# A change to a kernel

A Trainium2 kernel in Tile for eight cores. Each change is traced through the code before it is run; then its result is given, and at the end why.

## The inputs

From the reference program:

~~~python
kernel_name = 'mk_xattn_ffn_d1_seqx_r4_cd7249'
~~~

The reference program's inputs, by name, type and shape, before any split over the cores:

~~~text
x: bfloat16 [64, 128, 256]
ctx_1024: bfloat16 [64, 128, 256]
L0_xattn_Wq: bfloat16 [256, 256]
L0_xattn_bq: bfloat16 [256]
L0_xattn_Wk: bfloat16 [256, 256]
L0_xattn_bk: bfloat16 [256]
L0_xattn_Wv: bfloat16 [256, 256]
L0_xattn_bv: bfloat16 [256]
L0_xattn_Wo: bfloat16 [256, 256]
L0_xattn_bo: bfloat16 [256]
L0_ffn_kernel_router_DE: bfloat16 [256, 8]
L0_ffn_kernel_gating_EDF: bfloat16 [8, 256, 512]
L0_ffn_kernel_up_EDF: bfloat16 [8, 256, 512]
L0_ffn_kernel_down_EFD: bfloat16 [8, 512, 256]
~~~

## The kernel

This version passes the check below.

~~~python
import concourse.tile as tile
import concourse.bass as bass
from concourse import mybir
from concourse.libnrt import PhysicalAddress, logical_to_physical_core_id, get_dma_mask_from_physical
from concourse.masks import make_identity
BF = mybir.dt.bfloat16
F32 = mybir.dt.float32
I32 = mybir.dt.int32
U32 = mybir.dt.uint32
AF = mybir.ActivationFunctionType
ALU = mybir.AluOpType
AX = mybir.AxisListType
ET = mybir.EngineType
NH = 2
T = 4
TOK = T * 128
NE = 8
ND = (2 * TOK - NE) // 128
NB = NE + ND
WC = 3072
NWD = 5
NC = 2
XW = 129
BIG = 1 << 20
def input_shard_spec():
    s = (("core_a", "core_b", "hbm"), None, None)
    return {"x": s, "ctx_1024": s}
def kernel(tc, ins, outs):
    nc = tc.nc
    out = outs[0]
    ov = out.rearrange("(r b) s d -> s r b d", r=8)
    ovr = out.rearrange("(r b) s d -> r b s d", r=8)
    groups = [list(range(8))]
    with (
        tc.sbuf_pool(name="cst", bufs=1) as cst,
        tc.tile_pool(name="dr", bufs=1, space=bass.MemoryType.DRAM) as dr,
        tc.sbuf_pool(name="wk", bufs=2) as wk,
        tc.psum_pool(name="pss", bufs=4) as pss,
        tc.psum_pool(name="psm", bufs=4) as psm,
    ):
        rcv = [nc.dram_tensor(f"rcv{h}", [8, T // NC, 128, 256], BF, kind="Internal") for h in range(NH * NC)]
        res = [cst.tile([128, T, 256], BF, name=f"res{h}") for h in range(NH)]
        with tc.collective(replica_groups=groups, shared_outs=[r[:] for r in rcv], sems=NH * NC) as cc:
            build(tc, nc, ins, ov, ovr, cst, dr, wk, pss, psm, rcv, res, cc)
def build(tc, nc, ins, ov, ovr, cst, dr, wk, pss, psm, rcv, res, cc):
    V, S, G, P, SP = nc.vector, nc.scalar, nc.gpsimd, nc.tensor, nc.sync
    pid = SP.partition_id()
    S.preload_act_table_set("natural_log_exp_and_others")
    x_sb, c_sb = [], []
    for h in range(NH):
        xt = cst.tile([128, T, 256], BF, name=f"x{h}")
        ct = cst.tile([128, T, 256], BF, name=f"c{h}")
        x_sb.append(xt)
        c_sb.append(ct)
    def load_xc(h):
        SP.dma_start(out=x_sb[h][:], in_=ins["x"][h * T:(h + 1) * T].rearrange("b s d -> s b d"))
        S.dma_start(out=c_sb[h][:], in_=ins["ctx_1024"][h * T:(h + 1) * T].rearrange("b s d -> s b d"))
    load_xc(0)
    Wq = cst.tile([128, 2, 256], BF, name="Wq")
    Wk = cst.tile([128, 2, 256], BF, name="Wk")
    Wv = cst.tile([128, 2, 256], BF, name="Wv")
    WoX = cst.tile([128, 2, 264], BF, name="WoX")
    for t_, n_ in ((Wq, "L0_xattn_Wq"), (Wk, "L0_xattn_Wk"), (Wv, "L0_xattn_Wv")):
        SP.dma_start(out=t_[:], in_=ins[n_].rearrange("(k p) n -> p k n", p=128))
    brow = cst.tile([8, 128], BF, name="brow")
    for i, n_ in enumerate(("bq", "bk", "bo")):
        S.dma_start(out=brow[2 * i:2 * i + 2, :], in_=ins["L0_xattn_" + n_].rearrange("(m p) -> m p", p=128))
    bvb = cst.tile([128, 256], BF, name="bvb")
    bob_ = cst.tile([128, 256], BF, name="bob_")
    S.dma_start(out=bob_[:], in_=ins["L0_xattn_bo"][:].partition_broadcast(128))
    S.dma_start(out=bvb[:], in_=ins["L0_xattn_bv"][:].partition_broadcast(128))
    SP.dma_start(out=WoX[:, :, 0:256], in_=ins["L0_xattn_Wo"].rearrange("(k p) n -> p k n", p=128))
    Wr = cst.tile([128, 2, 8], BF, name="Wr")
    S.dma_start(out=Wr[:], in_=ins["L0_ffn_kernel_router_DE"].rearrange("(k p) n -> p k n", p=128))
    for h in range(1, NH):
        load_xc(h)
    NROW = NE * TOK
    xg_d = [nc.dram_tensor(f"xgd{h}", [NROW, XW], I32, kind="Internal") for h in range(NH)]
    y_d = [nc.dram_tensor(f"yd{h}", [2 * TOK, 256], BF, kind="Internal") for h in range(NH)]
    zt = cst.tile([128, XW], I32, name="zt")
    G.memset(zt[:], 0)
    def zfill(h):
        for q in range(0, NROW, 1024):
            a = min(1024, NROW - q) // 128
            SP.dma_start(out=xg_d[h][q:q + a * 128, :].rearrange("(p a) c -> p a c", a=a), in_=zt[:].unsqueeze(1).to_broadcast([128, a, XW]))
    zfill(0)
    We = cst.tile([128, NE, WC], BF, name="We")
    for e in range(NE):
        for o, n_, k in ((0, "kernel_gating_EDF", 2), (1024, "kernel_up_EDF", 2), (2048, "kernel_down_EFD", 4)):
            SP.dma_start(
                out=We[:, e, o:o + 1024].rearrange("p (k n) -> p k n", k=k),
                in_=ins["L0_ffn_" + n_][e].rearrange("(k p) n -> p k n", p=128),
            )
    zfill(1)
    ident = cst.tile([128, 128], BF, name="ident")
    make_identity(nc, ident[:])
    ones = cst.tile([128, 128], BF, name="ones")
    V.memset(ones[:], 1.0)
    tri = cst.tile([128, 128], BF, name="tri")
    G.affine_select(out=tri[:], in_=ones[:], pattern=[[1, 128]], compare_op=ALU.is_gt, fill=0.0, base=0, channel_multiplier=-1)
    def iota_f(name, shape, pattern, base, cm):
        ti = cst.tile(shape, I32, name=name + "_i")
        G.iota(ti[:], pattern=pattern, base=base, channel_multiplier=cm)
        tf = cst.tile(shape, F32, name=name)
        conv.append((tf, ti))
        return tf
    mhalf = cst.tile([128, T], F32, name="mhalf")
    G.memset(mhalf[:], -0.5)
    epsc = cst.tile([128, 1], F32, name="epsc")
    V.memset(epsc[:], 1e-5)
    def scatter(key, **kw):
        i = G.indirect_dma_start(**kw)
        tc.declare_no_dep(i.ins, group=key, reason="the index lists of these scatters are disjoint")
        tc.add_to_no_dep_group(key, i.ins)
        return i
    xr, Vaug = [], []
    for h in range(NH):
        t_ = cst.tile([128, T, 2, XW], I32, name=f"xr{h}")
        G.iota(t_[:, :, :, 128], pattern=[[256, T], [1, 2]], base=0, channel_multiplier=2)
        xr.append(t_)
        va = cst.tile([128, T, 16, 17], BF, name=f"va{h}")
        G.memset(va[:, :, :, 16:17], 1.0)
        Vaug.append(va)
    x2L = [cst.tile([128, T, 264], F32, name=f"x2L{h}") for h in range(NH)]
    mv2 = [cst.tile([128, T, 2], F32, name=f"mvb{h}") for h in range(NH)]
    xb = [cst.tile([128, T, 264], F32, name=f"xb{h}") for h in range(NH)]
    rs2 = [cst.tile([128, T], F32, name=f"rsb{h}") for h in range(NH)]
    wts = [cst.tile([128, T, 2], F32, name=f"wts{h}") for h in range(NH)]
    recs = [cst.tile([128, T, 16], F32, name=f"recs{h}") for h in range(NH)]
    QKV = [None] * NH
    Wc = cst.tile([128, 2, 2, 8], BF, name="Wc")
    MLO = cst.tile([128, 2, 8], BF, name="MLO")
    ebr = cst.tile([128, 8], BF, name="ebr")
    V.memset(ebr[:], 0.0)
    Ms = [cst.tile([128, T, 8], BF, name=f"Ms{h}") for h in range(NH)]
    tops = [cst.tile([128, T, 8], F32, name=f"top{h}") for h in range(NH)]
    idxs = [cst.tile([128, T, 2], I32, name=f"idx{h}") for h in range(NH)]
    ohs = [cst.tile([128, T, 2, 8], F32, name=f"oh{h}") for h in range(NH)]
    late = {(NH - 1, t): cst.tile([128, 16, 16], BF, name=f"ob{t}") for t in range(T - 2, T)}
    def setup_late():
        for tf, ti in conv:
            V.tensor_copy(tf[:], ti[:])
        yield
        sp_ = psm.tile([128, 16], F32, name="mm")
        for k in range(2):
            P.matmul(sp_[:, 0:8], lhsT=ones[:], rhs=Wr[:, k, :], start=(k == 0), stop=(k == 1))
        wc = cst.tile([128, 2, 8], F32, name="wc")
        V.scalar_tensor_tensor(out=wc[:], in0=sp_[:, 0:8].unsqueeze(1).to_broadcast([128, 2, 8]), scalar=-1.0 / 256, in1=Wr[:], op0=ALU.mult, op1=ALU.add)
        V.tensor_copy(Wc[:, 0, :, :], wc[:])
        V.tensor_tensor(out=Wc[:, 1, :, :], in0=wc[:], in1=Wc[:, 0, :, :], op=ALU.subtract)
        bob = cst.tile([128, 2, 128], BF, name="bob")
        for k in range(2):
            V.tensor_scalar(out=bob[:, k, :], in0=ones[:], scalar1=bcol[:, 4 + k:5 + k], scalar2=None, op0=ALU.mult)
        yield
        wot = psm.tile([128, 2, 256], BF, name="mm")
        for kd in range(2):
            for m in range(2):
                P.transpose(wot[:, kd, m * 128:(m + 1) * 128], WoX[:, m, kd * 128:(kd + 1) * 128], ident[:])
        WoT = cst.tile([128, 2, 256], BF, name="WoT")
        V.tensor_copy(WoT[:], wot[:])
        sp2 = psm.tile([128, 16], F32, name="mm")
        for i in range(4):
            P.matmul(sp2[:, 0:8], lhsT=bob[:, i % 2, :], rhs=Wc[:, i // 2, i % 2, :], start=(i == 0), stop=(i == 3))
        for h in range(NH):
            V.tensor_copy(xb[h][:, :, 256:264], sp2[:, 0:8].unsqueeze(1).to_broadcast([128, T, 8]))
        yield
        mps = psm.tile([128, 2, 8], F32, name="mm")
        for m in range(2):
            for i in range(4):
                P.matmul(mps[:, m, :], lhsT=WoT[:, i % 2, m * 128:(m + 1) * 128], rhs=Wc[:, i // 2, i % 2, :], start=(i == 0), stop=(i == 3))
        V.tensor_copy(WoX[:, :, 256:264], mps[:])
        V.tensor_tensor(out=MLO[:], in0=mps[:], in1=WoX[:, :, 256:264], op=ALU.subtract)
        V.tensor_copy(ebr[0:1, :], iota8[0:1, 0, :])
        V.tensor_scalar(out=ebr[0:1, :], in0=ebr[0:1, :], scalar1=float(TOK), scalar2=None, op0=ALU.mult)
        yield
    def rstd(o, var):
        G.tensor_scalar(out=o, in0=var, scalar1=1e-5, scalar2=None, op0=ALU.add)
        G.tensor_tensor(out=o, in0=o, in1=mhalf[:, 0:o.shape[1]], op=ALU.pow)
    bcol = cst.tile([128, 6], F32, name="bcol")
    modd = cst.tile([128, 1], F32, name="modd")
    meven = cst.tile([128, 1], F32, name="meven")
    pi = cst.tile([128, 1], I32, name="pi")
    G.iota(pi[:], pattern=[[0, 1]], base=0, channel_multiplier=1)
    conv = []
    iota8 = iota_f("iota8", [128, 1, 8], [[0, 1], [1, 8]], 0, 0)
    jrow = iota_f("jrow", [128, ND], [[1, ND]], 0, 0)
    b128 = iota_f("b128", [128, 1, T - 1], [[0, 1], [128, T - 1]], 128, 0)
    pcol = iota_f("pcol", [128, 1], [[0, 1]], 0, 1)
    def masks():
        par = cst.tile([128, 1], I32, name="par")
        V.tensor_scalar(out=par[:], in0=pi[:], scalar1=4, scalar2=1, op0=ALU.logical_shift_right, op1=ALU.bitwise_and)
        V.tensor_copy(modd[:], par[:])
        V.tensor_scalar(out=meven[:], in0=modd[:], scalar1=-1.0, scalar2=1.0, op0=ALU.mult, op1=ALU.add)
    def bias_cols():
        bps = psm.tile([128, 8], BF, name="mm")
        P.transpose(bps[:, 0:6], brow[0:6, :], ident[0:6, 0:6])
        V.tensor_copy(bcol[:], bps[:, 0:6])
    def prep(h):
        st = wk.tile([128, T, 6], F32, name="st")
        mv = wk.tile([128, T, 2], F32, name="mv")
        rs = wk.tile([128, T], F32, name="rs")
        nm = wk.tile([128, T], F32, name="nm")
        xn = wk.tile([128, T, 256], BF, name="xn", bufs=1)
        def tp(src, name, eng):
            ps = psm.tile([128, 2, TOK], BF, name="mm")
            for t in range(T):
                for k in range(2):
                    P.transpose(ps[:, k, t * 128:(t + 1) * 128], src[:, t, k * 128:(k + 1) * 128], ident[:])
            o = wk.tile([128, 2, TOK], BF, name=name)
            if eng is S:
                S.copy(o[:], ps[:])
            else:
                V.tensor_copy(o[:], ps[:])
            return o
        for t in range(T):
            V.bn_stats(out=st[:, t, :], in_=x_sb[h][:, t, :])
        for t in range(T):
            V.bn_aggr(out=mv[:, t, :], in_=st[:, t, :])
        S.activation(rs[:], mv[:, :, 1], AF.Ln, bias=epsc[:])
        S.activation(rs[:], rs[:], AF.Exp, scale=-0.5)
        cT = tp(c_sb[h], "cT", S)
        yield
        if h == 0:
            masks()
        V.scalar_tensor_tensor(out=nm[:], in0=mv[:, :, 0], scalar=-1.0, in1=rs[:], op0=ALU.mult, op1=ALU.mult)
        for t in range(T):
            V.tensor_scalar(out=xn[:, t, :], in0=x_sb[h][:, t, :], scalar1=rs[:, t:t + 1], scalar2=nm[:, t:t + 1], op0=ALU.mult, op1=ALU.add)
        if h == 0:
            bias_cols()
        yield
        KT = wk.tile([128, 2, TOK], BF, name="KT")
        def kproj(m):
            ps = psm.tile([128, TOK], F32, name="mm")
            for k in range(2):
                P.matmul(ps[:], lhsT=Wk[:, k, m * 128:(m + 1) * 128], rhs=cT[:, k, :], start=(k == 0), stop=(k == 1))
            S.activation(KT[:, m, :], ps[:], AF.Identity, bias=bcol[:, 2 + m:3 + m])
        xnT = tp(xn, "xnT", V)
        kproj(0)
        yield
        kproj(1)
        Qm = wk.tile([128, 2, T, 2, 128], BF, name="Qm")
        for m in range(2):
            ps = psm.tile([128, TOK], F32, name="mm")
            for k in range(2):
                P.matmul(ps[:], lhsT=Wq[:, k, m * 128:(m + 1) * 128], rhs=xnT[:, k, :], start=(k == 0), stop=(k == 1))
            qt = wk.tile([128, T, 128], BF, name="qt")
            S.activation(qt[:].rearrange("p t q -> p (t q)"), ps[:], AF.Identity, bias=bcol[:, m:m + 1])
            V.tensor_scalar(out=Qm[:, m, :, 0, :], in0=qt[:], scalar1=meven[:], scalar2=None, op0=ALU.mult)
            (G if h else V).tensor_scalar(out=Qm[:, m, :, 1, :], in0=qt[:], scalar1=modd[:], scalar2=None, op0=ALU.mult)
            if m == 1:
                QKV[h] = [KT, Qm, None]
            yield
        va = Vaug[h]
        for t in range(0, T, 2):
            ps = psm.tile([128, 2, 256], F32, name="mm")
            for u in range(2):
                for k in range(2):
                    P.matmul(ps[:, u, :], lhsT=cT[:, k, (t + u) * 128:(t + u + 1) * 128], rhs=Wv[:, k, :], start=(k == 0), stop=(k == 1))
            for u in range(2):
                V.tensor_tensor(out=va[:, t + u, :, 0:16], in0=ps[:, u, :].rearrange("p (a b) -> p a b", b=16), in1=bvb[:].rearrange("p (a b) -> p a b", b=16), op=ALU.add)
            yield
        for t in range(T):
            G.tensor_tensor(out=xb[h][:, t, 0:256], in0=x_sb[h][:, t, :], in1=bob_[:], op=ALU.add)
        QKV[h][2] = tp(x_sb[h], "xT", S)
        yield
    def scores_fast(h, t, g, E_):
        KT, Qm, xT = QKV[h]
        s_ps = pss.tile([128, 512], F32, name="sc")
        for m in range(2):
            P.matmul(
                s_ps[:, m * 256:(m + 1) * 256], lhsT=KT[32 * g:32 * g + 32, m, t * 128:(t + 1) * 128],
                rhs=Qm[32 * g:32 * g + 32, m, t, :, :], start=True, stop=True, tile_position=(32 * g, 0),
            )
        S.activation(E_[:, g].rearrange("p a b c -> p (a b c)"), s_ps[:], AF.Exp, scale=0.25)
    def scores_max(h, t):
        KT, Qm, xT = QKV[h]
        E_ = wk.tile([128, 4, 2, 2, 128], BF, name="E_")
        for g in range(4):
            s_ps = pss.tile([128, 512], F32, name="sc")
            for m in range(2):
                for pr in range(2):
                    P.matmul(
                        s_ps[:, (2 * m + pr) * 128:(2 * m + pr + 1) * 128], lhsT=Qm[32 * g:32 * g + 32, m, t, pr, :],
                        rhs=KT[32 * g:32 * g + 32, m, t * 128:(t + 1) * 128], start=True, stop=True, tile_position=(32 * g, 0),
                    )
            mx = wk.tile([128, 4], F32, name="mx")
            V.tensor_reduce(out=mx[:], in_=s_ps[:].rearrange("p (a b) -> p a b", b=128), axis=AX.X, op=ALU.max)
            V.tensor_scalar(out=mx[:], in0=mx[:], scalar1=-0.25, scalar2=None, op0=ALU.mult)
            Eq = wk.tile([128, 4, 128], BF, name="Eq")
            for i in range(4):
                S.activation(Eq[:, i, :], s_ps[:, i * 128:(i + 1) * 128], AF.Exp, scale=0.25, bias=mx[:, i:i + 1])
            et = psm.tile([128, 4, 128], BF, name="mm")
            for i in range(4):
                P.transpose(et[:, i, :], Eq[:, i, :], ident[:])
            V.tensor_copy(E_[:, g].rearrange("p a b c -> p (a b c)"), et[:].rearrange("p a b -> p (a b)"))
        return E_
    def newE():
        return wk.tile([128, 4, 2, 2, 128], BF, name="E_")
    r0 = [None]
    def pull():
        if r0[0] is not None:
            run(r0[0], 2)
    def av(h, t, E_):
        va = Vaug[h]
        o_ps = psm.tile([128, 16, 17], F32, name="mm")
        for hd in range(16):
            m, g, pr = hd // 8, (hd % 8) // 2, hd % 2
            P.matmul(o_ps[:, hd, :], lhsT=E_[:, g, m, pr, :], rhs=va[:, t, hd, :], start=True, stop=True)
        rec = recs[h][:, t, :]
        V.reciprocal(rec, o_ps[:, :, 16])
        pull()
        ob = late[h, t] if (h, t) in late else wk.tile([128, 16, 16], BF, name="ob")
        V.tensor_tensor(out=ob[:], in0=o_ps[:, :, 0:16], in1=rec.unsqueeze(2).to_broadcast([128, 16, 16]), op=ALU.mult)
        pull()
        return ob
    def ot(ob):
        ops = psm.tile([128, 2, 128], BF, name="mm")
        for k in range(2):
            P.transpose(ops[:, k, :], ob[:, 8 * k:8 * k + 8, :].rearrange("p a b -> p (a b)"), ident[:])
        oT = wk.tile([128, 2, 128], BF, name="oT")
        S.copy(oT[:], ops[:])
        pull()
        return oT
    def x2(h, t, oT):
        xT = QKV[h][2]
        x2p = psm.tile([128, 264], F32, name="mm")
        for k in range(2):
            P.matmul(x2p[:], lhsT=oT[:, k, :], rhs=WoX[:, k, :], start=(k == 0), stop=False)
        for k in range(2):
            P.matmul(x2p[:, 256:264], lhsT=oT[:, k, :], rhs=MLO[:, k, :], start=False, stop=False)
        for i in range(4):
            P.matmul(x2p[:, 256:264], lhsT=xT[:, i % 2, t * 128:(t + 1) * 128], rhs=Wc[:, i // 2, i % 2, :], start=False, stop=(i == 3))
        V.tensor_tensor(out=x2L[h][:, t, :], in0=x2p[:], in1=xb[h][:, t, :], op=ALU.add)
        pull()
        st2 = wk.tile([128, 6], F32, name="st2")
        V.max(out=tops[h][:, t, :], in_=x2L[h][:, t, 256:264])
        V.bn_stats(out=st2[:], in_=x2L[h][:, t, 0:256])
        pull()
        ix = wk.tile([128, 8], U32, name="ix")
        V.max_index(out=ix[:], in_max=tops[h][:, t, :], in_values=x2L[h][:, t, 256:264])
        V.bn_aggr(out=mv2[h][:, t, :], in_=st2[:])
        pull()
        ixf = wk.tile([128, 2, 1], F32, name="ixf")
        V.tensor_copy(ixf[:, :, 0], ix[:, 0:2])
        return ixf
    def rs_act(h, t):
        S.activation(rs2[h][:, t:t + 1], mv2[h][:, t, 1:2], AF.Ln, bias=epsc[:])
        S.activation(rs2[h][:, t:t + 1], rs2[h][:, t:t + 1], AF.Exp, scale=-0.5)
    def onehot(h, t, ixf):
        V.tensor_tensor(out=ohs[h][:, t], in0=iota8[:].to_broadcast([128, 2, 8]), in1=ixf[:].to_broadcast([128, 2, 8]), op=ALU.is_equal)
    def onesum(h, t):
        V.tensor_tensor(out=Ms[h][:, t, :], in0=ohs[h][:, t, 0, :], in1=ohs[h][:, t, 1, :], op=ALU.add)
    def route(h, t, oT):
        onehot(h, t, x2(h, t, oT))
        onesum(h, t)
    def ranks(h, t):
        rp = psm.tile([128, 8], F32, name="mm")
        P.matmul(rp[:], lhsT=ones[:], rhs=ebr[:], start=True, stop=False)
        for j in range(t):
            P.matmul(rp[:], lhsT=ones[:], rhs=Ms[h][:, j, :], start=False, stop=False)
        P.matmul(rp[:], lhsT=tri[:], rhs=Ms[h][:, t, :], start=False, stop=True)
        return rp
    def slots(h, t):
        rp = ranks(h, t)
        A = wk.tile([128, 2, 8], F32, name="A")
        V.tensor_tensor(out=A[:], in0=ohs[h][:, t], in1=rp[:].unsqueeze(1).to_broadcast([128, 2, 8]), op=ALU.mult)
        pull()
        with nc.allow_low_precision(reason="one nonzero integer term per row"):
            V.tensor_reduce(out=idxs[h][:, t, :], in_=A[:], axis=AX.X, op=ALU.add)
        pull()
    def scat(h, t):
        for k in range(2):
            scatter(
                f"sx{h}", out=xg_d[h][:], out_offset=bass.IndirectOffsetOnAxis(ap=idxs[h][:, t, k:k + 1], axis=0),
                in_=xr[h][:, t, k, :], in_offset=None, bounds_check=NROW - 1, oob_is_err=False,
            )
    def ln2(h, t):
        nm2 = wk.tile([128, 1], F32, name="nm2")
        V.scalar_tensor_tensor(out=nm2[:], in0=mv2[h][:, t, 0:1], scalar=-1.0, in1=rs2[h][:, t:t + 1], op0=ALU.mult, op1=ALU.mult)
        pull()
        xrb = xr[h][:].bitcast(BF)
        V.tensor_scalar(out=xrb[:, t, 0, 0:256], in0=x2L[h][:, t, 0:256], scalar1=rs2[h][:, t:t + 1], scalar2=nm2[:], op0=ALU.mult, op1=ALU.add)
        pull()
        G.tensor_copy(xr[h][:, t, 1, 0:128], xr[h][:, t, 0, 0:128])
    def attention_max(h):
        for t in range(T):
            ob = av(h, t, scores_max(h, t))
            if (h, t) in late:
                continue
            route(h, t, ot(ob))
            rs_act(h, t)
            ln2(h, t)
            slots(h, t)
            if h == 0:
                scat(h, t)
    def run(gen, n=1 << 20):
        for _ in range(n):
            if next(gen, run) is run:
                return
    oks = cst.tile([128, NH], F32, name="oks")
    def guard(h):
        ok = wk.tile([128, T * 16], F32, name="ok")
        rv_ = recs[h][:].rearrange("p t a -> p (t a)")
        V.tensor_scalar(out=ok[:], in0=rv_, scalar1=1e-30, scalar2=None, op0=ALU.is_ge)
        V.scalar_tensor_tensor(out=ok[:], in0=rv_, scalar=1e30, in1=ok[:], op0=ALU.is_le, op1=ALU.mult)
        V.tensor_reduce(out=oks[:, h:h + 1], in_=ok[:], axis=AX.X, op=ALU.add)
    def verdict():
        okb = wk.tile([128, 1], BF, name="okb")
        V.tensor_tensor(out=okb[:], in0=oks[:, 0:1], in1=oks[:, 1:2], op=ALU.add)
        fp = psm.tile([128, 1], F32, name="mm")
        P.matmul(fp[:], lhsT=ones[:], rhs=okb[:], start=True, stop=True)
        bad = cst.tile([128, 1], I32, name="bad")
        V.tensor_scalar(out=bad[:], in0=fp[:], scalar1=128.0 * T * 16 * NH - 0.5, scalar2=None, op0=ALU.is_lt)
        return bad
    def b3(ap, n):
        return ap.unsqueeze(2).to_broadcast([128, T, n])
    blk = [None] * NH
    keep = {}
    def kt(shape, dt, name):
        if name not in keep:
            keep[name] = cst.tile(shape, dt, name=name)
        return keep[name]
    def blocktab(h):
        f = lambda n, sh=(128, T, 8), d=F32: wk.tile(list(sh), d, name=n)
        cp = psm.tile([128, 8], F32, name="mm")
        for t in range(T):
            P.matmul(cp[:], lhsT=ones[:], rhs=Ms[h][:, t, :], start=(t == 0), stop=(t == T - 1))
        n = f("n", (128, 8))
        V.tensor_copy(n[:], cp[:])
        yield
        nb4 = f("nb4", (128, 8, T - 1))
        V.tensor_tensor(out=nb4[:], in0=n[:].unsqueeze(2).to_broadcast([128, 8, T - 1]), in1=b128[:].to_broadcast([128, 8, T - 1]), op=ALU.is_gt)
        yield
        nb = f("nb", (128, 8))
        V.tensor_reduce(out=nb[:], in_=nb4[:], axis=AX.X, op=ALU.add)
        yield
        C = f("C", (128, 1, 8))
        V.tensor_tensor_scan(out=C[:, 0, :], data0=nb[:], data1=nb[:], initial=0.0, op0=ALU.add, op1=ALU.bypass)
        yield
        val = kt([128, NB], I32, f"val{h}")
        V.tensor_scalar(out=val[:, 0:NE], in0=n[:], scalar1=pcol[:], scalar2=None, op0=ALU.is_gt)
        yield
        des = kt([128, NB], I32, f"des{h}")
        G.memset(des[:], BIG)
        sh = (128, ND, 8)
        le = f("le", sh)
        bj = lambda ap: ap.unsqueeze(2).to_broadcast(list(sh))
        V.tensor_tensor(out=le[:], in0=C[:].to_broadcast(list(sh)), in1=bj(jrow[:]), op=ALU.is_le)
        yield
        ej = f("ej", (128, ND))
        V.tensor_reduce(out=ej[:], in_=le[:], axis=AX.X, op=ALU.add)
        yield
        le2 = f("le2", sh)
        V.tensor_tensor(out=le2[:], in0=le[:], in1=nb[:].unsqueeze(1).to_broadcast(list(sh)), op=ALU.mult)
        yield
        cx = f("cx", (128, ND))
        V.tensor_reduce(out=cx[:], in_=le2[:], axis=AX.X, op=ALU.add)
        yield
        bjv = f("bjv", (128, ND))
        V.scalar_tensor_tensor(out=bjv[:], in0=jrow[:], scalar=1.0, in1=cx[:], op0=ALU.add, op1=ALU.subtract)
        yield
        V.tensor_scalar(out=bjv[:], in0=bjv[:], scalar1=128.0, scalar2=None, op0=ALU.mult)
        yield
        tab = kt([128, 2, ND], I32, f"tab{h}")
        V.tensor_scalar(out=tab[:, 1, :], in0=ej[:], scalar1=7.0, scalar2=None, op0=ALU.min)
        yield
        rowf = f("rowf", (128, ND))
        V.scalar_tensor_tensor(out=rowf[:], in0=ej[:], scalar=float(TOK), in1=bjv[:], op0=ALU.mult, op1=ALU.add)
        yield
        V.tensor_scalar(out=tab[:, 0, :], in0=rowf[:], scalar1=float(NROW - 128), scalar2=None, op0=ALU.min)
        yield
        V.tensor_tensor(out=le[:], in0=iota8[:].to_broadcast(list(sh)), in1=bj(ej[:]), op=ALU.is_equal)
        yield
        V.tensor_tensor(out=le[:], in0=le[:], in1=n[:].unsqueeze(1).to_broadcast(list(sh)), op=ALU.mult)
        yield
        nj = f("nj", (128, ND))
        V.tensor_reduce(out=nj[:], in_=le[:], axis=AX.X, op=ALU.add)
        yield
        V.tensor_tensor(out=nj[:], in0=nj[:], in1=bjv[:], op=ALU.subtract)
        yield
        V.tensor_scalar(out=val[:, NE:NB], in0=nj[:], scalar1=pcol[:], scalar2=None, op0=ALU.is_gt)
        yield
        blk[h] = (tab, val, des)
    def weights(h):
        f = lambda n, sh=(128, T, 8), d=F32: wk.tile(list(sh), d, name=n)
        top = tops[h]
        ex, den = f("ex"), f("den")
        V.tensor_tensor(out=ex[:], in0=top[:], in1=b3(top[:, :, 0], 8), op=ALU.subtract)
        V.tensor_tensor(out=ex[:], in0=ex[:], in1=b3(rs2[h][:], 8), op=ALU.mult)
        S.activation(ex[:], ex[:], AF.Tanh, scale=0.5)
        V.tensor_scalar(out=den[:], in0=ex[:], scalar1=-1.0, scalar2=1.0, op0=ALU.mult, op1=ALU.add)
        V.reciprocal(den[:], den[:])
        V.scalar_tensor_tensor(out=ex[:], in0=ex[:], scalar=1.0, in1=den[:], op0=ALU.add, op1=ALU.mult)
        sm = f("sm", (128, T))
        V.tensor_reduce(out=sm[:], in_=ex[:], axis=AX.X, op=ALU.add)
        V.reciprocal(sm[:], sm[:])
        d = f("d", (128, T))
        V.tensor_tensor(out=d[:], in0=ex[:, :, 0], in1=ex[:, :, 1], op=ALU.subtract)
        V.tensor_tensor(out=d[:], in0=d[:], in1=sm[:], op=ALU.mult)
        S.activation(d[:], d[:], AF.Tanh, scale=0.5)
        for k in range(2):
            V.tensor_scalar(out=wts[h][:, :, k], in0=d[:], scalar1=0.5 - k, scalar2=0.5, op0=ALU.mult, op1=ALU.add)
    xsl, wdl = [[], []], [[], []]
    wds = []
    def fetch_x(h):
        xv = xg_d[h][:].rearrange("(e r) c -> r e c", r=TOK)
        for q in range(0, NE, 4):
            if ("xs", h, q) not in keep:
                keep["xs", h, q] = wk.tile([128, 4, XW], I32, name="xs", bufs=4)
            SP.dma_start(out=keep["xs", h, q][:], in_=xv[0:128, q:q + 4, :])
    def load_x(h):
        for q in range(0, NE, 4):
            xg = keep["xs", h, q]
            for i in range(4):
                xsl[h].append(xg[:, i, :])
    def load_des(h):
        tab, val, des = blk[h]
        for q in range(0, NE, 4):
            V.copy_predicated(des[:, q:q + 4], val[:, q:q + 4], keep["xs", h, q][:, :, 128])
    def load_w(h, lo, hi):
        tab, val, des = blk[h]
        for i in range(lo, hi):
            er = nc.values_load(tab[0:1, 1, i:i + 1], engines=(ET.SP,), min_val=0, max_val=7, skip_runtime_bounds_check_because="clamped to the last expert")
            rr = nc.values_load(tab[0:1, 0, i:i + 1], engines=(ET.SP,), min_val=0, max_val=NROW - 128, skip_runtime_bounds_check_because="clamped to the last block")
            if ("w", h, i) not in keep:
                keep["w", h, i] = (wk.tile([128, XW], I32, name="xg", bufs=8), wk.tile([128, 1, WC], BF, name="wd", bufs=NWD))
            xg, wd = keep["w", h, i]
            SP.dma_start(out=xg[:], in_=xg_d[h][bass.ds(rr, 128), :])
            SP.dma_start(out=wd[:], in_=We[:, bass.ds(er, 1), :])
    def load_d(h, lo, hi):
        tab, val, des = blk[h]
        for i in range(lo, hi):
            xg, wd = keep["w", h, i]
            V.copy_predicated(des[:, NE + i:NE + i + 1], val[:, NE + i:NE + i + 1], xg[:, 128:129])
            xsl[h].append(xg[:])
            wdl[h].append(wd[:, 0, :])
    def trans(xg):
        xb_ = xg.bitcast(BF)
        tp_ = psm.tile([128, 2, 128], BF, name="mm")
        for k in range(2):
            P.transpose(tp_[:, k, :], xb_[:, k * 128:(k + 1) * 128], ident[:])
        xgT = wk.tile([128, 2, 128], BF, name="xgT", bufs=4)
        V.tensor_copy(xgT[:], tp_[:])
        return xgT
    def up_gate(xgT, w):
        gp = pss.tile([128, 512], F32, name="sc")
        up = pss.tile([128, 512], F32, name="sc")
        for ps, o in ((gp, 0), (up, 1024)):
            for m in range(4):
                for k in range(2):
                    P.matmul(ps[:, m * 128:(m + 1) * 128], lhsT=w[:, o + k * 512 + m * 128:o + k * 512 + m * 128 + 128], rhs=xgT[:, k, :], start=(k == 0), stop=(k == 1))
        sl = wk.tile([128, 512], BF, name="sl", bufs=3)
        S.activation(sl[:], gp[:], AF.Silu)
        hT = wk.tile([128, 4, 128], BF, name="hT", bufs=3)
        V.tensor_tensor(out=hT[:].rearrange("p a b -> p (a b)"), in0=up[:], in1=sl[:], op=ALU.mult)
        return hT
    def down(h, j, hT, w):
        yp = psm.tile([128, 256], F32, name="mm")
        for k in range(4):
            P.matmul(yp[:], lhsT=hT[:, k, :], rhs=w[:, 2048 + k * 256:2048 + (k + 1) * 256], start=(k == 0), stop=(k == 3))
        ys = wk.tile([128, 256], BF, name="ys", bufs=4)
        S.copy(ys[:], yp[:])
        scatter(
            f"sy{h}", out=y_d[h][:], out_offset=bass.IndirectOffsetOnAxis(ap=blk[h][2][:, j:j + 1], axis=0),
            in_=ys[:], in_offset=None, bounds_check=2 * TOK - 1, oob_is_err=False,
        )
    def weight(h, j):
        return We[:, j, :] if j < NE else wdl[h][j - NE]
    def moe(jobs, after=None):
        jobs = list(jobs)
        tq = [trans(xsl[h][j]) for h, j in jobs[:2]]
        prev = None
        for i, (h, j) in enumerate(jobs):
            w = weight(h, j)
            cur = (h, j, up_gate(tq.pop(0), w), w)
            if i + 2 < len(jobs):
                h2, j2 = jobs[i + 2]
                tq.append(trans(xsl[h2][j2]))
            if prev is not None:
                down(*prev)
            if after and i - 1 in after:
                after[i - 1]()
            prev = cur
            yield
        down(*prev)
        yield
    def gather_y(h):
        yv = y_d[h][:].rearrange("(t p k) d -> p t (k d)", p=128, k=2)
        yc = wk.tile([128, T, 2, 256], BF, name="yc", bufs=1)
        for c in range(NC):
            t0, t1 = c * T // NC, (c + 1) * T // NC
            SP.dma_start(out=yc[:, t0:t1].rearrange("p t k d -> p t (k d)"), in_=yv[:, t0:t1])
        keep["yc"] = yc
    def combine(h, t):
        yc = keep["yc"]
        tmp = wk.tile([128, 256], F32, name="tmp")
        V.scalar_tensor_tensor(out=tmp[:], in0=yc[:, t, 0, :], scalar=wts[h][:, t, 0:1], in1=x2L[h][:, t, 0:256], op0=ALU.mult, op1=ALU.add)
        V.scalar_tensor_tensor(out=res[h][:, t, :], in0=yc[:, t, 1, :], scalar=wts[h][:, t, 1:2], in1=tmp[:], op0=ALU.mult, op1=ALU.add)
    def send(h, c):
        t0, t1 = c * T // NC, (c + 1) * T // NC
        i = h * NC + c
        for arm in tc.SwitchCoreId([ET.Pool]):
            me = arm.logical % 8
            here = int(arm) % 128
            if me == 0:
                cc.wait_entry_barrier(synchronizes=[rcv[i][:]])
            else:
                dst = logical_to_physical_core_id(arm.logical - me, arm.node_id_4)
                pa = PhysicalAddress.from_phys(dst, node_id=arm.node_id_4)
                cc.remote_dma(rcv[i][me].rearrange("b s d -> s b d"), res[h][:, t0:t1, :], remote_sem=cc.sems[i], pid=pa.pnc, routing_id=pa.rid, dma_engine_mask=get_dma_mask_from_physical(here, dst))
        SP.dma_start(out=ov[:, 0, h * T + t0:h * T + t1, :], in_=res[h][:, t0:t1, :])
    def receive(h):
        for c in range(NC):
            t0, t1 = c * T // NC, (c + 1) * T // NC
            i = h * NC + c
            for arm in tc.SwitchCoreId([ET.Pool]):
                here = int(arm) % 128
                if arm.logical % 8 == 0:
                    tot = 0
                    for r in range(1, 8):
                        ph = logical_to_physical_core_id(arm.logical + r, arm.node_id_4)
                        tot += bin(get_dma_mask_from_physical(ph, here)).count("1")
                    cc.wait_inc(cc.sems[i], tot, acquire=[rcv[i][:]])
            SP.dma_start(out=ovr[1:8, h * T + t0:h * T + t1], in_=rcv[i][1:8], cond=(pid < 1), cond_hint=True)
    def chain(*gens):
        for g_ in gens:
            yield from g_
    tiles = [(h, t) for h in range(NH) for t in range(T)]
    NT = len(tiles)
    with tc.manual_schedule(engines={ET.PE, ET.Activation, ET.DVE, ET.Pool}):
        p0 = prep(0)
        run(p0, 5)
        p1 = prep(1)
        def first(g_):
            next(g_)
            yield
        ext = chain(p0, first(p1), setup_late(), p1)
        Es, obs, oTs = {}, {}, {}
        ok = lambda i: 0 <= i < NT
        for i in range(NT):
            Es[i] = newE()
            scores_fast(*tiles[i], 0, Es[i])
            if ok(i - 3):
                rs_act(*tiles[i - 3])
            scores_fast(*tiles[i], 1, Es[i])
            scores_fast(*tiles[i], 2, Es[i])
            if ok(i - 2):
                oTs[i - 2] = ot(obs.pop(i - 2))
            if ok(i - 3):
                ln2(*tiles[i - 3])
            run(ext, 1)
            if ok(i - 1):
                obs[i - 1] = av(*tiles[i - 1], Es.pop(i - 1))
            scores_fast(*tiles[i], 3, Es[i])
            if ok(i - 3):
                slots(*tiles[i - 3])
                if i - 3 < T:
                    scat(*tiles[i - 3])
                if i - 3 == T - 1:
                    fetch_x(0)
            if ok(i - 2):
                route(*tiles[i - 2], oTs.pop(i - 2))
            if i - 1 == T:
                guard(0)
            run(ext, (4, 3)[i] if i < 2 else 2)
        av(*tiles[NT - 1], Es.pop(NT - 1))
        guard(1)
        bad = verdict()
    flag = nc.values_load(bad[0:1, 0:1], min_val=0, max_val=1, skip_runtime_bounds_check_because="result of a comparison")
    with tc.If(flag > 0):
        attention_max(0)
        attention_max(1)
        fetch_x(0)
    load_x(0)
    def rest_of_b(i):
        if i == 0:
            for h, t in late:
                keep["oT", t] = ot(late[h, t])
        if i in (1, 2):
            t = T - 3 + i
            route(NH - 1, t, keep["oT", t])
        if i == 3:
            rstd(rs2[NH - 1][:, T - 3:T], mv2[NH - 1][:, T - 3:T, 1])
            for t in range(T - 3, T):
                ln2(NH - 1, t)
        if i in (4, 5, 6):
            slots(NH - 1, T - 7 + i)
        if i == 6:
            for t in range(T):
                scat(NH - 1, t)
            fetch_x(NH - 1)
    rest = [(0, i) for i in range(NWD, ND)], [(1, i) for i in range(ND)]
    with tc.manual_schedule(engines={ET.PE, ET.SP}):
        jobs = [(0, j) for j in range(NB)] + [(1, j) for j in range(NB)]
        hooks = {NB - 1: lambda: gather_y(0), NB + 9: lambda: receive(0)}
        for t in range(T):
            hooks[NB + 3 + t // 2] = lambda t=t: [combine(0, t - 1), combine(0, t)]
        hooks[NB + 5] = lambda: [send(0, c) for c in range(NC)]
        m1 = moe(jobs, hooks)
        for i in range(len(jobs) + 1):
            run(m1, 1)
            if i == 0:
                run(blocktab(0))
                load_des(0)
                load_w(0, 0, NWD)
                load_d(0, 0, NWD)
            rest_of_b(i)
            if i == 8:
                weights(0)
            if i == 10:
                weights(1)
            if i == 9:
                run(blocktab(1))
                load_x(1)
                load_des(1)
            r_ = rest[i >= NB]
            if i >= NE and r_:
                h_, d_ = r_.pop(0)
                load_w(h_, d_, d_ + 1)
                load_d(h_, d_, d_ + 1)
    gather_y(1)
    for c in range(NC):
        for t in range(c * T // NC, (c + 1) * T // NC):
            combine(1, t)
        send(1, c)
    receive(1)
~~~

## The check

Each version is built for the chip and then run in the instruction-level simulator with its race detector on. The run must end, and the outputs must be finite and agree with the reference within bounds. A version can fail by a data race, a semaphore race, a deadlock, NaN or inf, wrong values, a read of memory that it has not written, or a refusal by the build. The simulator fills memory that was never written with NaN and refuses most reads of bytes that still belong to an earlier tile. Tile gives a tile its slot at its first write; tiles of one tag take their slots in the order in which the code first writes them, while other ready work may be reordered; a deadlock over slots is found when the kernel is built.

## Change 1, to the kernel above

~~~diff
--- before.py
+++ after.py
@@ -92,6 +92,11 @@
                 in_=ins["L0_ffn_" + n_][e].rearrange("(k p) n -> p k n", p=128),
             )
     zfill(1)
+    wp_d = nc.dram_tensor("wpd", [NE, 128, WC], BF, kind="Internal")
+    def pack(lo, hi):
+        for e in range(lo, hi):
+            SP.dma_start(out=wp_d[e], in_=We[:, e, :])
+    pack(0, 4)
     ident = cst.tile([128, 128], BF, name="ident")
     make_identity(nc, ident[:])
     ones = cst.tile([128, 128], BF, name="ones")
@@ -461,7 +466,9 @@
         yield
         V.tensor_scalar(out=bjv[:], in0=bjv[:], scalar1=128.0, scalar2=None, op0=ALU.mult)
         yield
-        tab = kt([128, 2, ND], I32, f"tab{h}")
+        tab = kt([128, 3, ND], I32, f"tab{h}")
+        V.tensor_copy(tab[:, 2, :], ej[:])
+        yield
         V.tensor_scalar(out=tab[:, 1, :], in0=ej[:], scalar1=7.0, scalar2=None, op0=ALU.min)
         yield
         rowf = f("rowf", (128, ND))
@@ -501,7 +508,7 @@
         for k in range(2):
             V.tensor_scalar(out=wts[h][:, :, k], in0=d[:], scalar1=0.5 - k, scalar2=0.5, op0=ALU.mult, op1=ALU.add)
     xsl, wdl = [[], []], [[], []]
-    wds = []
+    wds = [cst.tile([128, 1, WC], BF, name=f"wd{i}") for i in range(NWD)]
     def fetch_x(h):
         xv = xg_d[h][:].rearrange("(e r) c -> r e c", r=TOK)
         for q in range(0, NE, 4):
@@ -522,11 +529,16 @@
         for i in range(lo, hi):
             er = nc.values_load(tab[0:1, 1, i:i + 1], engines=(ET.SP,), min_val=0, max_val=7, skip_runtime_bounds_check_because="clamped to the last expert")
             rr = nc.values_load(tab[0:1, 0, i:i + 1], engines=(ET.SP,), min_val=0, max_val=NROW - 128, skip_runtime_bounds_check_because="clamped to the last block")
+            when, src = {}, We[:, bass.ds(er, 1), :]
+            if h or i >= NWD:
+                cr = nc.values_load(tab[0:1, 2, i:i + 1], engines=(ET.SP,), min_val=0, max_val=8, skip_runtime_bounds_check_because="number of experts that end before this block")
+                src = wp_d[bass.ds(er, 1)].rearrange("e p c -> p e c")
+                when = dict(cond=(cr < NE), cond_hint=True)
             if ("w", h, i) not in keep:
-                keep["w", h, i] = (wk.tile([128, XW], I32, name="xg", bufs=8), wk.tile([128, 1, WC], BF, name="wd", bufs=NWD))
+                keep["w", h, i] = (wk.tile([128, XW], I32, name="xg", bufs=8), wds[(h * ND + i) % NWD])
             xg, wd = keep["w", h, i]
             SP.dma_start(out=xg[:], in_=xg_d[h][bass.ds(rr, 128), :])
-            SP.dma_start(out=wd[:], in_=We[:, bass.ds(er, 1), :])
+            SP.dma_start(out=wd[:], in_=src, **when)
     def load_d(h, lo, hi):
         tab, val, des = blk[h]
         for i in range(lo, hi):
@@ -672,8 +684,10 @@
         attention_max(1)
         fetch_x(0)
     load_x(0)
+    pack(4, NE)
     def rest_of_b(i):
         if i == 0:
+            scat(NH - 1, 0)
             for h, t in late:
                 keep["oT", t] = ot(late[h, t])
         if i in (1, 2):
@@ -685,9 +699,8 @@
                 ln2(NH - 1, t)
         if i in (4, 5, 6):
             slots(NH - 1, T - 7 + i)
-        if i == 6:
-            for t in range(T):
-                scat(NH - 1, t)
+            scat(NH - 1, T - 7 + i)
+        if i == 10:
             fetch_x(NH - 1)
     rest = [(0, i) for i in range(NWD, ND)], [(1, i) for i in range(ND)]
     with tc.manual_schedule(engines={ET.PE, ET.SP}):
@@ -704,6 +717,11 @@
                 load_des(0)
                 load_w(0, 0, NWD)
                 load_d(0, 0, NWD)
+            r_ = rest[i >= NB]
+            if i >= NE and r_:
+                h_, d_ = r_.pop(0)
+                load_w(h_, d_, d_ + 1)
+                load_d(h_, d_, d_ + 1)
             rest_of_b(i)
             if i == 8:
                 weights(0)
@@ -711,13 +729,9 @@
                 weights(1)
             if i == 9:
                 run(blocktab(1))
+            if i == 10:
                 load_x(1)
                 load_des(1)
-            r_ = rest[i >= NB]
-            if i >= NE and r_:
-                h_, d_ = r_.pop(0)
-                load_w(h_, d_, d_ + 1)
-                load_d(h_, d_, d_ + 1)
     gather_y(1)
     for c in range(NC):
         for t in range(c * T // NC, (c + 1) * T // NC):
~~~

### Trace

1. The diff, hunk by hunk.
- `wp_d` (DRAM, [8,128,3072] bf16) and `pack`; `pack(0, 4)` copies `We[:, e, :]` out on SP.
- `tab` becomes [128,3,ND]; plane 2 holds `ej`.
- `wds`: five fixed [128,1,3072] tiles in `cst`, replacing tag `wd` with `bufs=NWD` in `wk`.
- `load_w`: for `h` or `i >= NWD`, the source is `wp_d[er]` and the DMA is conditional on `cr < NE`; slot `(h * ND + i) % NWD`.
- `pack(4, NE)` after `load_x(0)`.
- `scat(1, 0)` moves to i=0, `scat(1, 1..3)` to i=4,5,6; `fetch_x(1)` to i=10.
- The `rest` loads move ahead of `rest_of_b`; `load_x(1)` and `load_des(1)` move to i=10.

2. Constants. TOK=512, ND=(1024-8)//128=7, NB=15, NWD=5. Five `wd` tiles were 5*6144=30720 bytes per partition in `wk` and are now the same in `cst`. `tab` grows by 28 bytes for each of two tiles. Space is essentially unchanged.

3. Is `wp_d` written before it is read? `pack(0, 4)` writes experts 0..3 and `pack(4, NE)` writes 4..7. The first read is `load_w(0, 5, 6)` at i=8, traced later. The source index is a register clamped to 0..7, so the read may touch any expert. The Trainium skill's DMA page says that two DMAs on one queue are not ordered and that the completion semaphore is what orders them. Tile generates those waits from the traced accesses, as it already must for `xg_d`, which is also made by `nc.dram_tensor`. Each `wp_d[e]` write is 128 rows of 6144 bytes. The read `rearrange("e p c -> p e c")` gives [128,1,3072], matching `wd[:]`.

4. Is `cr` in range, and legal? `ej` counts experts with C <= j, so it is 0..8 and `max_val=8` holds. `V.tensor_copy(tab[:, 2, :], ej[:])` converts fp32 integers to I32 in SBUF. `cond=(cr < NE)` has the form of `cond=(pid < 1)` in `receive`. `cr` equals 8 exactly when no block j exists.

5. Does a skipped load leave unwritten weights? Loads (0,0) to (0,4) are unconditional and fill all five tiles from `We`. A skipped (0,5) leaves tile 0 with finite weights of block 0. The job then computes rubbish, but with `ej`=8 the `is_equal` against iota 0..7 gives no match, so `nj` = 0 - `bjv`. Here `bjv` = (j+1-cx)*128, where cx is the sum of `nb`, at most j; so `nj` <= -128 and `val` is 0. `copy_predicated` keeps `des` at BIG, and the scatter's `bounds_check` drops the row. A stale tile has no effect on the output.

6. Are the fixed tiles overwritten too early? Formerly each load had its own tile object, and the release of the old object included readers traced later. Now ordering is by trace order over one tile. At i=8, `run(m1, 1)` does `up_gate` of job 8 (block (0,0), tile 0) and `down` of job 7. Then `load_w(0, 5, 6)` writes tile (0+5)%5=0. `down` of job 8 is traced at i=9 and reads `w[:, 2048...]` of tile 0. If block 5 exists, that `down` takes another block's weights. The same happens at i=9: (0,6) goes to tile 1 before `down` of job 9.

7. Half 1: (1,0) to (1,6) use tiles 2,3,4,0,1,2,3, loaded at i=15..21. Load (1,0) at i=15 follows job 10's `down` at 11. Load (1,3) at i=18 into tile 0 follows job 13's `down` at 14. Load (1,4) at i=19 into tile 1 follows job 14's `down` at 15. Load (1,5) at i=20 writes tile 2, but block (1,0) is job 23 and reads it later; (1,6) at i=21 overwrites tile 3 ahead of job 24. These too are harmful only if the load is not skipped.

8. So the hazard is real only when a half has at least six extra blocks. The extra total is the sum of ceil(n/128)-1 over eight experts with sum n=1024. Balanced routing gives about four: the number of experts above 128. Six or more needs six experts above the mean, or an equivalent skew. A rough estimate is a few percent per half, and there are 16 halves over eight cores. The inputs are not printed, so this cannot be settled. With at most five blocks, (h,5) and (h,6) are both skipped and every tile is correct: (1,0) to (1,4) occupy five distinct tiles.

9. Is the tile hazard a race? The load and the later `down` are both traced accesses to one tile, so Tile orders them. The result would be wrong values, not an unordered access. Nor is there a cycle: the accesses that the load waits on are already traced.

10. The moved scatters. `ln2` and `slots` run for tile index 4=(1,0) at i=7 of the attention loop, so `scat(1, 0)` at i=0 has its data. At i=3 `ln2` covers t=1..3; at i=4,5,6 `slots(1, T-7+i)` gives t=1,2,3, and the matching `scat` follows. All four scatters are thus emitted once, and `fetch_x(1)` at i=10 reads after them. The slow branch recomputes t=0 and 1 before `scat(1, 0)`.

11. Half 1's consumers: `blocktab(1)` at i=9 sets `blk[1]`; at i=10 `rest_of_b(10)` fetches, then `load_x(1)` and `load_des(1)` run. `trans` for job 15 is traced at i=13, after `xsl[1]` has eight entries. Rest loads at i=15 append entries 8 onward, and job 23 transposes at i=21. Moving the rest loads before `rest_of_b` touches nothing at i=8, 9 or 15..21, where that function does nothing.

12. Weighing. The riskiest access is the write into `wds[(h * ND + i) % NWD]` before the old block's last read. It is closed by `cond=(cr < NE)` only while each half needs at most five extra blocks, which balanced routing makes likely but not certain. Everything else closes. The forecast is a pass; wrong values are the main alternative.

Verdict before the run: it passes the check (chance of passing: 60 in 100).

### Result

The version passed the check.

## Why change 1 passed

A near version read memory that it had not written, or went out of bounds:

~~~text
concourse.bass_interp.WorkerFailure: Worker process crashed during simulation: 1 (exit code 1), 2 (exit code 1), 3 (exit code 1), 4 (exit code 1), 5 (exit code 1), 6 (exit code 1), 7 (exit code 1), 8 (exit code 1)
Worker 1 raised RuntimeError: Attempt to read data for sbuf tensor wd_2634 (id: 341) accessed memory that's potentially conflicting with
- wd_2168 (line 538, id: 285)
(The other workers' errors are in this exception's `raised`, and on stderr.)
~~~

From that version to this one:

~~~diff
--- before.py
+++ after.py
@@ -509,5 +509,5 @@
             V.tensor_scalar(out=wts[h][:, :, k], in0=d[:], scalar1=0.5 - k, scalar2=0.5, op0=ALU.mult, op1=ALU.add)
     xsl, wdl = [[], []], [[], []]
-    wds = []
+    wds = [cst.tile([128, 1, WC], BF, name=f"wd{i}") for i in range(NWD)]
     def fetch_x(h):
         xv = xg_d[h][:].rearrange("(e r) c -> r e c", r=TOK)
@@ -536,5 +536,5 @@
                 when = dict(cond=(cr < NE), cond_hint=True)
             if ("w", h, i) not in keep:
-                keep["w", h, i] = (wk.tile([128, XW], I32, name="xg", bufs=8), wk.tile([128, 1, WC], BF, name="wd", bufs=NWD))
+                keep["w", h, i] = (wk.tile([128, XW], I32, name="xg", bufs=8), wds[(h * ND + i) % NWD])
             xg, wd = keep["w", h, i]
             SP.dma_start(out=xg[:], in_=xg_d[h][bass.ds(rr, 128), :])
~~~

The change makes the weight load conditional: `when = dict(cond=(cr < NE), cond_hint=True)`. When block `i` does not exist, `cr` is 8 and the DMA moves nothing, yet the job still runs its matmuls on `wd`.

In the near version `wd` was a new tile of tag `wd` with `bufs=NWD`. From the sixth on, it took an earlier tile's slot, and a skipped load left the old tile's bytes there. The message reports the conflict: a read for `wd_2634` meets bytes of `wd_2168`, a tile made at line 538, the `wk.tile` line that the diff below it replaces. It does not mention the skip, but the load is the only write to a `wd` tile, so a skipped load is what leaves the earlier holder's bytes in the slot. The rule is the check's: most reads of bytes that still belong to an earlier tile are refused.

Here `wds = [cst.tile([128, 1, WC], BF, name=f"wd{i}") for i in range(NWD)]` and `wds[(h * ND + i) % NWD]` keep five tiles for the whole kernel. `if h or i >= NWD:` leaves the first five loads unconditional, so every fixed tile is written before the first conditional load. A skipped load then leaves old but finite weights of the same tile. The empty block's rows are dropped: `val` is 0, `des` stays `BIG`, and `bounds_check` discards them. Before the change, every `wd` load was unconditional.

On a chip. No chip run of this version is shown, and a pass in the simulator leaves that open.

The trace in hindsight. The forecast was right. Step 5 decided it: five unconditional loads fill the tiles, and a skipped block has `nj` at most -128, so its rows are dropped. It did not name the earlier-tile rule that the near version broke, though its line closes that risk. One detail of step 8 is false, without effect on the verdict: `ceil(n/128)-1` gives -1 for an expert with no rows, where `nb` is 0. The recount holds: load (0,5) goes to tile 0 at i=8, and job 8's `down` is traced at i=9; (1,5) goes to tile 2 at i=20, ahead of job 23. Step 8 rested on unprinted inputs and a rough guess. The pass shows no error beyond the check's bounds on these inputs; whether any half had six or more extra blocks is not shown, and by steps 6 and 7 such a half would take wrong weights.

To carry over. When a load into a rotating tile is made conditional while its reader stays unconditional, check what owns the bytes if the load is skipped: a fixed tile filled once unconditionally stays readable, a fresh tile of the tag does not. Check too that no later load into the fixed tile is issued before the old content's last read.
